# A change to a kernel

A Trainium2 kernel in raw Bass. Each change is traced through the code before it is run; then its result is given, and at the end why.

## The inputs

From the reference program:

~~~python
kernel_name = 'mk_gnn_resnorm_d4_gnn_r8_d2a9d0'
~~~

The reference program's inputs, by name, type and shape:

~~~text
x: float32 [512, 512]
src: int32 [16384]
dst: int32 [16384]
edge_weight: float32 [16384]
L0_gnn_Wqkv: float32 [1536, 512]
L0_gnn_bqkv: float32 [1536]
L0_gnn_Wo: float32 [512, 512]
L0_gnn_bo: float32 [512]
L0_gnn_W1: float32 [512, 512]
L0_gnn_b1: float32 [512]
L0_gnn_g1: float32 [512]
L0_gnn_beta1: float32 [512]
L0_gnn_g2: float32 [512]
L0_gnn_beta2: float32 [512]
L1_gnn_wc: float32 [512, 512]
L1_gnn_wn: float32 [512, 512]
L1_gnn_bias: float32 [512]
L2_gnn_Wq: float32 [512, 512]
L2_gnn_bq: float32 [512]
L2_gnn_Wk: float32 [512, 512]
L2_gnn_bk: float32 [512]
L2_gnn_Wv: float32 [512, 512]
L2_gnn_bv: float32 [512]
L2_gnn_Wo: float32 [512, 512]
L2_gnn_bo: float32 [512]
L2_gnn_W1: float32 [512, 1024]
L2_gnn_b1: float32 [1024]
L2_gnn_W2: float32 [1024, 512]
L2_gnn_b2: float32 [512]
L2_gnn_g1: float32 [512]
L2_gnn_be1: float32 [512]
L2_gnn_g2: float32 [512]
L2_gnn_be2: float32 [512]
L3_gnn_W: float32 [512, 1024]
L3_gnn_b: float32 [512]
~~~

## The kernel

This version passes the check below. Parts that the changes do not touch are left out, as marked.

~~~python
import concourse.bass as bass
from concourse import mybir
from contextlib import ExitStack
FP32 = mybir.dt.float32
BF16 = mybir.dt.bfloat16
FP16 = mybir.dt.float16
I32 = mybir.dt.int32
ALU = mybir.AluOpType
ACT = mybir.ActivationFunctionType
AX = mybir.AxisListType
P = 128
N = 512
D = 512
NB = N // P
H = 8
HD = D // H
# ... lines 17 to 20 left out
NWIN = N // WIN
GI = 4
NI = NG // GI
CH = 2 * GI
CODE = 18
ROWS = CODE + 3
BIT = 16.0
PAIRS = NG // 2
EARLY = 3 * NI // 4
AHEAD = 3
# ... lines 31 to 41 stand in the diff
    order = []
    def add(stage, index, engine):
        order.append(((stage,) + tuple(index), engine))
    for b in range(NB):
        add("QT", (b,), "A")
    for b in range(NB):
        add("KT", (b,), "A")
    for c, names in enumerate(beside_scatter()):
        for name in names:
            add(name[0], name[1:], "A")
        for b in range(NB):
            if c == min(b * NB + NB - 1 + AHEAD, NI - 1):
                add("V", (b,), "A")
# ... lines 55 to 63 left out
    for b in range(NB):
        add("WO", (b,), "D")
    for b in range(NB + 1):
        if b < NB:
            add("HT", (b,), "A")
        if b:
            add("W1", (b - 1,), "D")
    for b in range(NB + 1):
        if b:
            add("BETA", (b - 1,), "A")
        if b < NB:
            add("X1T", (b,), "A")
        if b:
# ... lines 77 to 91 stand in the diff
    for b in range(NB // 2, NB):
        add("WO2", (b,), "D")
    for b in range(NB // 2, NB):
        add("HT2", (b,), "A")
    for f in range(2 * NB):
        add("FT", (f,), "A")
    for b in range(NB):
        add("FF", (b,), "D")
    for b in range(NB + 1):
        if b < NB:
            add("X3T", (b,), "A")
        if b:
            add("Z1", (b - 1,), "D")
# ... lines 105 to 109 left out
ORDER = ring_order()
POS = {name: k for k, (name, _) in enumerate(ORDER)}
EMPTIED = {}
for _k, (_name, _engine) in enumerate(ORDER):
    EMPTIED[_name] = (_engine, 1 + sum(e == _engine for _, e in ORDER[:_k]))
def ring_banks():
    claims = [name for name, _ in ORDER]
    for b in range(NB):
        claims.remove(("V", b))
        claims.insert(claims.index(beside_scatter()[b * NB + AHEAD][0]), ("V", b))
    bank_at, before, last_in, turn, held = {}, {}, {}, 0, None
    for name in claims:
# ... lines 122 to 128 stand in the diff
        last_in[turn % R] = name
        turn += 1
    return bank_at, before
RING_BANK, RING_BEFORE = ring_banks()
VECTORS_0 = ["bv0", "bo0", "b10", "g10", "be10", "g20", "be20"]
VECTORS_2 = ["bv2", "bo2", "b22", "g12", "be12", "g22", "be22"]
def gnn_program(nc, a, out):
    ctx = ExitStack()
    with ctx:
        def sb(name, shape, dt=FP32):
            return ctx.enter_context(nc.sbuf_tensor(name, shape, dt))
        def sem(name):
            return ctx.enter_context(nc.semaphore(name))
        X = sb("X", [P, NB, D])
        HH = sb("HH", [P, NB, D])
        RB = sb("RB", [P, NB, D])
        QB = sb("QB", [P, NB, N])
        KB = sb("KB", [P, NB, N])
        VB = sb("VB", [P, NB, D])
        WA = sb("WA", [P, 4, NB, D])
        XT = WA[:, 3, :, :]
        WB = sb("WB", [P, NB, D])
        WC = sb("WC", [P, NB, D])
        A_SD = sb("A_SD", [P, NB, N])
# ... lines 153 to 167 stand in the diff
        B_DS = WA[:, 1, :, :]
        probsT = [XT, WA[:, 2, :, :]]
        vec = sb("vec", [P, 9, D])
        col = sb("col", [P, 6, NB])
        q0s = sb("q0s", [P, 2, NB])
        ident = sb("ident", [P, P])
        ones_row = sb("ones_row", [1, P])
        eps = sb("eps", [P, 1])
# ... lines 176 to 179 left out
        nmax = sb("nmax", [P, H * NB])
# ... lines 181 to 210 left out
        ident_16 = sb("ident_16", [P, P], BF16)
# ... lines 212 to 229 left out
        bank_all = ctx.enter_context(nc.psum_tensor("banks", [P, 4, 512], FP32))
        bank = [bank_all[:, i, :] for i in range(4)]
        ring_all = ctx.enter_context(nc.psum_tensor("ring", [P, R, 512], FP32))
        ring = [ring_all[:, i, :] for i in range(R)]
        turned_codes = [bank[i].bitcast(BF16) for i in range(2)]
        group_bank = [bank[i][:, 0:NB * 2 * WIN].rearrange("p (k b n) -> p k b n", b=NB, k=2) for i in range(GI)]
        loads = {}
# ... lines 237 to 239 left out
        ring_full = sem("ring_full")
        act_emptied = sem("act_emptied")
        dve_emptied = sem("dve_emptied")
# ... lines 243 to 283 left out
        head_done = sem("head_done")
        out_taken = sem("out_taken")
        stats_ready = sem("stats_ready")
        std_ready = sem("std_ready")
        h_ready = sem("h_ready")
        x_ready = sem("x_ready")
        values_ready = sem("values_ready")
        resid_ready = sem("resid_ready")
# ... lines 292 to 299 stand in the diff
        soft_sum = sem("soft_sum")
# ... lines 301 to 307 stand in the diff
            engine, count = EMPTIED[name]
            eng.wait_ge(act_emptied if engine == "A" else dve_emptied, count)
        def wait_full(eng, name):
# ... lines 311 to 316 stand in the diff
            return w.rearrange("(k p) n -> p k n", p=P)
        all_loads = ["src", "dst", "ew", "wk0", "wv0", "x", "wo0", "w10", "wcn", "bias1", "b3",
                     "col", "wqk2", "wv2", "wo2", "w12a", "w12b", "w22", "w3a", "w3b"] + VECTORS_0 + VECTORS_2
        all_loads += [f"{name}_{k}" for name in ("xT", "wq0") for k in range(NB)]
        for name in all_loads:
            load_sem(name)
        slot = {v: i for i, v in enumerate(VECTORS_0)} | {v: i for i, v in enumerate(VECTORS_2)} | \
            {"bias1": 7, "b3": 8}
        @block.sync
        def _(sp):
            def load(name, dst, src):
                sp.dma_start(dst, src).then_inc(loads[name], 16)
# ... lines 329 to 336 left out
            load("col", col[:, :, :], a["cols"].rearrange("p (g k) -> p g k", k=NB))
            load("wk0", WA[:, 1, :, :], blocks(a["wqkv0"][:, D:2 * D]))
            load("wv0", WA[:, 2, :, :], blocks(a["wqkv0"][:, 2 * D:3 * D]))
            load("bv0", vec[:, slot["bv0"], :], a["bqkv0"][2 * D:3 * D].partition_broadcast(P))
            for v in VECTORS_0[1:] + ["bias1", "b3"]:
                load_vector(v)
            sp.wait_ge(bias_built, 1)
            load("x", X[:, :, :], blocks(a["x"]))
            load("wo0", WB[:, :, :], blocks(a["wo0"]))
            load("w10", WC[:, :, :], blocks(a["w10"]))
            wait_full(sp, ("BD", NB - 1))
            load("w12b", W_SD[:, :, :], blocks(a["w12"][:, D:2 * D]))
            wait_full(sp, ("PT", H - 1, NB - 1))
# ... lines 350 to 357 stand in the diff
            load("wv2", WC[:, :, :], blocks(a["wv2"]))
# ... lines 359 to 365 stand in the diff
            load("w3b", w3[:, 1, :, :], blocks(a["w3"][D:2 * D, :]))
            for b in range(NB):
                sp.wait_ge(h_ready, 2 * NB + b + 1)
                sp.dma_start(out[b * P:(b + 1) * P, :], HH[:, b, :]).then_inc(out_stored, 16)
            sp.wait_ge(out_stored, 16 * NB)
        @block.gpsimd
        def _(pool):
            steps = [0]
            def link(ins):
                steps[0] += 1
                ins.then_inc(pool_step, 1)
                pool.wait_ge(pool_step, steps[0])
# ... lines 378 to 394 left out
            pool.tensor_copy(ident_16[:, :], ident[:, :]).then_inc(consts, 1)
# ... lines 396 to 403 left out
            for c in range(2, EARLY):
                pool.tensor_tensor(src_hot_of(c),
                                   iota_2[:, :, :].rearrange("p (q n) j -> p q n j", q=1).broadcast_to([P, GI, P, 2]),
                                   lo_key[:, c * CH:(c + 1) * CH].rearrange("p (q n j) -> p q n j", n=1, j=2).broadcast_to(
                                       [P, GI, P, 2]), ALU.subtract).then_inc(key_distance, 1)
            pool.memset(A_SD[:, :, :], 0.0).then_inc(zeroed, 1)
            link(pool.memset(W_SD[:, :, :], NEG))
            for b in range(NB):
                pool.affine_select(out=W_SD[:, b, :], in_=W_SD[:, b, :], compare_op=ALU.not_equal, fill=0.0,
                                   base=b * P, pattern=[[-1, N]], channel_multiplier=1).then_inc(diag_set, 1)
# ... lines 414 to 431 left out
            for b in range(NB):
                wait_emptied(pool, ("V", b))
                pool.tensor_tensor(VB[:, b, :], VB[:, b, :], vec[:, slot["bv0"], :], ALU.add).then_inc(values_ready, 1)
            def resid(out_, x_, vector):
                pool.tensor_tensor(out_, x_, vec[:, slot[vector], :], ALU.add).then_inc(resid_ready, 1)
            def keep_input(w):
# ... lines 438 to 440 left out
                for block_ in blocks_:
                    pool.tensor_tensor(block_, block_, ident[:, :].rearrange("p (k n) -> p k n", k=1).broadcast_to(
# ... lines 443 to 445 left out
            keep_input(WC[:, :, :])
            pool.wait_ge(loads["x"], 16)
            pool.wait_ge(loads["bo0"], 16)
            pool.wait_ge(loads["be20"], 16)
            pool.wait_ge(row_max, H * NB)
            for b in range(NB):
                resid(RB[:, b, :], X[:, b, :], "bo0")
            for b in range(NB):
# ... lines 454 to 467 stand in the diff
                e, t = sT[:, u % 4, :, :], sum_tree[:, u % 2, :, :]
# ... lines 469 to 474 stand in the diff
                resid(RB[:, b, :], HH[:, b, :], "b22")
            pool.wait_ge(loads["be22"], 16)
            for b in range(NB):
                resid(VB[:, b, :], X[:, b, :], "be22")
            pool.wait_ge(loads["w3a"], 16)
            keep_input(w3[:, 0, :, :])
        @block.scalar
        def _(act):
            act.wait_ge(consts, 1)
            act.wait_ge(pads_cleared, 2)
            for code, k, value in ((code_l, CODE, 1.0), (code_l, CODE + 2, 1.0), (code_r, CODE + 1, 1.0),
                                   (code_r, CODE + 2, -CODE * BIT * BIT)):
                act.activation(code[:, :, k], ident[:, :], ACT.Copy, bias=value, scale=0.0).then_inc(code_column, 1)
            act.wait_ge(bits_ready, 1)
            act.activation(code_r[:, :, 0:CODE], bits_i[:, :, 0:CODE], ACT.Copy, bias=-BIT,
                           scale=2.0 * BIT).then_inc(code_ready, 1)
            act.wait_ge(loads["col"], 16)
            act.activation(q0s[:, 0, :], col[:, 0, :], ACT.Copy, scale=SCALE).then_inc(act_step, 1)
            act.activation(q0s[:, 1, :], col[:, 2, :], ACT.Copy, scale=SCALE).then_inc(act_step, 1)
            act.wait_ge(act_step, 2)
            def evac(name, dst, bias=None, scale=1.0, func=ACT.Identity, src=None):
                wait_full(act, name)
                src = bank_of(name)[:, :] if src is None else src(bank_of(name))
                if bias is None:
                    ins = act.activation(dst, src, ACT.Copy, scale=scale)
                else:
                    ins = act.activation(dst, src, func, bias=bias, scale=scale)
                ins.then_inc(act_emptied, 1)
            def turned(name, dst, b):
                evac(name, dst[:, :, b * P:(b + 1) * P], src=lambda t: t[:, :].rearrange("p (k n) -> p k n", k=NB))
            n_std = [0]
            def std():
                act.wait_ge(stats_ready, n_std[0] + 1)
                k = n_std[0] % STAT_SLOTS
                act.activation(sd[:, k, :], mv[:, k, 1:2], ACT.Sqrt, bias=eps[:, :]).then_inc(std_ready, 1)
                n_std[0] += 1
# ... lines 511 to 513 left out
            for r in range(4):
                act.wait_ge(codes_turned, 2 * r + 2)
                act.activation(rows_r[:, r * 1024:(r + 1) * 1024], turned_codes[1], ACT.Copy).then_inc(rows_r_ready, 1)
            for b in range(NB):
                evac(("QT", b), QB[:, b, :], bias=q0s[:, 0, b:b + 1], scale=SCALE)
            def early_hots(c):
# ... lines 520 to 522 left out
                act.activation(src_hot_of(c), src_hot_of(c), ACT.Relu, bias=1.0, scale=-1.0).then_inc(early_ready, 1)
# ... lines 524 to 528 left out
            def widen(slot_, hot_, ready, lap):
# ... lines 530 to 532 left out
                act.activation(src_wide[:, slot_, :, :, :], hot_,
                               ACT.Copy).then_inc(src_wide_ready, 1)
# ... lines 535 to 541 left out
            def take_counts(g, q):
                act.wait_ge(group_full, g + 1)
                act.wait_ge(group_added, g + 1)
                act.activation(cnt_g[:, q, :, :], group_bank[q][:, 0, :, :], ACT.Copy).then_inc(count_ready, 1)
# ... lines 546 to 591 left out
            for b in range(NB):
                turned(("HT", b), XT, b)
                norms_ahead(b + 1, 1)
            for _ in range(NB):
                std()
            turned(("X1T", 0), XT, 0)
            std()
            std()
            for b in range(1, NB + 1):
                evac(("BETA", b - 1), KB[:, b - 1, :])
                if b < NB:
                    turned(("X1T", b), XT, b)
                if b == 1:
                    std()
# ... lines 606 to 619 stand in the diff
            act.preload_act_table_set("natural_log_exp_and_others")
            def invert(u):
                act.wait_ge(soft_sum, u + 1)
                act.activation(sum_tree[:, u % 2, 3, :], sum_tree[:, u % 2, 0, :], ACT.Ln).then_inc(log_ready, 1)
                act.wait_ge(log_ready, u + 1)
                act.activation(sum_tree[:, u % 2, 3, :], sum_tree[:, u % 2, 3, :], ACT.Exp,
                               scale=-1.0).then_inc(inverse_ready, 1)
            def take_out(half):
                n = slice(half * UN, (half + 1) * UN)
                for i in range(2):
                    act.wait_ge(out_full, NB + 2 * half + i + 1)
                    act.activation(XT[:, 2 * i:2 * i + 2, n], bank[2 * half + i].rearrange("p (j n) -> p j n", n=UN),
                                   ACT.Copy).then_inc(out_taken, 1)
            def rectified(f, half, src):
                act.activation(FT[:, f, half * UN:(half + 1) * UN], src, ACT.Relu,
                               bias=col[:, 4 + f // NB, f % NB:f % NB + 1]).then_inc(
                                   act_emptied if half else side_evacuated, 1)
# ... lines 637 to 649 stand in the diff
            for _ in range(3):
                std()
            for b in range(NB // 2):
                act.wait_ge(side_full, 2 + b + 1)
                act.activation(XT[:, :, b * P:(b + 1) * P], bank[b].rearrange("p (k n) -> p k n", k=NB),
                               ACT.Copy).then_inc(side_evacuated, 1)
            std()
            for f in range(2 * NB):
                act.wait_ge(side_full, 4 + f + 1)
                rectified(f, 0, bank[f % 2][:, 0:UN])
            for b in range(NB // 2, NB):
                turned(("HT2", b), XT, b)
# ... lines 662 to 677 left out
        def _(dve):
            steps = [0]
            def link(ins):
                steps[0] += 1
                ins.then_inc(dve_step, 1)
                dve.wait_ge(dve_step, steps[0])
# ... lines 684 to 688 left out
            dve.tensor_reduce(mm[:, 0:1], nat[:, 1, :], AX.X, ALU.min).then_inc(tile_ranges, 1)
            dve.tensor_reduce(mm[:, 1:2], nat[:, 1, :], AX.X, ALU.max).then_inc(tile_ranges, 1)
# ... lines 691 to 696 left out
            for k in range(CODE):
                last = dve.tensor_scalar(bits_i[:, :, k].rearrange("p (t i) -> p t i", i=4),
                                         key_i.rearrange("p (i t) -> p t i", i=4), k, 1, ALU.logical_shift_right,
                                         ALU.bitwise_and)
            last.then_inc(bits_ready, 1)
# ... lines 702 to 740 left out
            dve.tensor_scalar(wide_i[:, :], base_row[:, NG:NG + 1], float(WIN - 1), None,
                              ALU.is_gt).then_inc(base_ready, 1)
# ... lines 743 to 750 left out
            def src_hots(slot_, keys):
                hot(src_hot[:, slot_, :, :, :], keys).then_inc(src_hot_ready, 1)
            def dst_hots(slot_, keys):
                hot(dst_hot[:, slot_, :, :, :], keys).then_inc(dst_hot_ready, GI)
            def weight_hots(slot_, weights, count):
                dve.wait_ge(dst_hot_ready, count * GI)
                dve.tensor_tensor(weight_hot[:, slot_, :, :, :], dst_hot[:, slot_, :, :, :],
                                  weights.rearrange("p (q n j) -> p q n j", n=1, j=2).broadcast_to([P, GI, P, 2]),
                                  ALU.mult).then_inc(weight_hot_ready, GI)
            def dst_part(c, q):
                keys = column_key[:, c * CH + 2 * q:c * CH + 2 * q + 2]
                dve.tensor_tensor(dst_hot[:, c % 2, q, :, :], iota_2[:, :, :],
                                  keys.rearrange("p (n j) -> p n j", n=1).broadcast_to([P, P, 2]),
                                  ALU.is_equal).then_inc(dst_hot_ready, 1)
            def weight_part(c, q):
                weights = last_weight[:, c * CH + 2 * q:c * CH + 2 * q + 2]
                dve.wait_ge(dst_hot_ready, c * GI + q + 1)
                dve.tensor_tensor(weight_hot[:, c % 2, q, :, :], dst_hot[:, c % 2, q, :, :],
                                  weights.rearrange("p (n j) -> p n j", n=1).broadcast_to([P, P, 2]),
                                  ALU.mult).then_inc(weight_hot_ready, 1)
# ... lines 771 to 775 left out
            for p in range(PAIRS):
                dve.wait_ge(pair_full, p + 1)
                dve.tensor_reduce(later_of[:, 2 * (p % 2):2 * (p % 2) + 2, p // 2, :],
                                  bank_all[:, p % 2 * 2:p % 2 * 2 + 2, 0:3 * P].rearrange("p r (c e) -> p r c e", e=P),
                                  AX.X, ALU.max).then_inc(pair_taken, 1)
# ... lines 781 to 793 left out
            def clear(g, q, base):
# ... lines 795 to 797 left out
                dve.scalar_tensor_tensor(out=win, in0=group_bank[q][:, 0, :, :], scalar=0.0, in1=win,
                                         op0=ALU.is_equal, op1=ALU.mult).then_inc(bias_cleared, 1)
# ... lines 800 to 826 left out
            with dve.Else():
                dve.tensor_copy(dst_rel, dstT).then_inc(rebuild_step, 1)
                with dve.Fori(0, NWIN) as w:
# ... lines 830 to 832 left out
                    dve.scalar_tensor_tensor(out=in_window, in0=dst_rel, scalar=float(WIN), in1=in_window,
                                             op0=ALU.is_lt, op1=ALU.mult).then_inc(rebuild_step, 1)
# ... lines 835 to 837 left out
                    dve.tensor_tensor(window_key, window_key, in_window, ALU.mult).then_inc(rebuild_step, 1)
                    dve.wait_ge(rebuild_step, w * 6 + 5)
                    dve.tensor_scalar(column_key, window_key, 1.0, None, ALU.subtract).then_inc(rebuild_step, 1)
# ... lines 841 to 850 left out
                    dve.tensor_scalar(dst_rel, dst_rel, float(WIN), None, ALU.subtract).then_inc(rebuild_step, 1)
            dve.engine_nop().then_inc(bias_built, 1)
            def row_least(h, b):
                k = h * NB + b
                dve.tensor_tensor_reduce(out=probs[:, k, :], in0=probs[:, k, :], in1=B_DS[:, b, :],
                                         scale=-1.0, scalar=3.0e38, op0=ALU.add, op1=ALU.min,
                                         accum_out=nmax[:, k:k + 1]).then_inc(row_max, 1)
            wait_emptied(dve, ("S", H - 1, NB - 1))
            for b in range(NB):
                if b % 2:
                    wait_full(dve, ("BD", b))
                    dve.tensor_copy(B_DS[:, b, :], bank_of(("BD", b))[:, :]).then_inc(dve_emptied, 1)
                wait_emptied(dve, ("BD", b))
                row_least(0, b)
            for h in range(H):
                for b in range(NB):
                    if h + 1 < H:
                        row_least(h + 1, b)
                    if b % 2:
# ... lines 870 to 872 left out
                        dve.tensor_copy(probsT[h % 2][:, :, b * P:(b + 1) * P],
                                        bank_of(("PT", h, b))[:, :].rearrange("p (k n) -> p k n", k=NB)
                                        ).then_inc(dve_emptied, 1)
                if 2 <= h < 2 + NB:
                    wait_full(dve, ("AD", h - 2))
                    dve.tensor_copy(A_DS[:, h - 2, :], bank_of(("AD", h - 2))[:, :]).then_inc(dve_emptied, 1)
                if h == H - 2:
                    dve.wait_ge(count_built, 1)
                    dve.tensor_reduce(cnt_s[:, :], A_SD[:, :, :], AX.X, ALU.add).then_inc(degree_ready, 1)
                    wait_emptied(dve, ("AD", NB - 1))
                    dve.tensor_reduce(cnt_d[:, :], A_DS[:, :, :], AX.X, ALU.add).then_inc(degree_ready, 1)
# ... lines 884 to 887 left out
            dve.wait_ge(exp_done, H * NB)
            link(dve.reciprocal(inverse_sums[:, :], row_sums[:, :]))
            by_row = inverse_sums[:, :].rearrange("p (h b) -> p b h", b=NB)
            for b in range(NB):
                dve.wait_ge(out_full, b + 1)
                dve.tensor_tensor(HH[:, b, :].rearrange("p (h d) -> p h d", h=H),
                                  bank[b][:, :].rearrange("p (h d) -> p h d", h=H),
                                  by_row[:, b, :].rearrange("p (h d) -> p h d", d=1).broadcast_to([P, H, HD]),
                                  ALU.mult).then_inc(out_taken, 1)
# ... lines 897 to 905 left out
            def moments(spread):
                done, k = spread
                dve.wait_ge(dve_step, done)
# ... lines 909 to 927 left out
            def take(name, dst, resid):
                wait_full(dve, name)
                dve.tensor_tensor(dst, bank_of(name)[:, :], resid, ALU.add).then_inc(dve_emptied, 1)
            def take_scaled(name, dst, scale, resid):
                wait_full(dve, name)
                dve.scalar_tensor_tensor(out=dst, in0=bank_of(name)[:, :], scalar=scale, in1=resid, op0=ALU.mult,
                                         op1=ALU.add).then_inc(dve_emptied, 1)
            def take_side(b):
                dve.wait_ge(side_full, b + 1)
                dve.tensor_tensor(HH[:, b, :], bank[b], RB[:, b, :], ALU.add).then_inc(side_taken, 1)
            def affine_norms(name, resids, gain, shift, first=0, end=NB, side=False):
                taken = [None] * NB
                for b in range(first, end + 1):
# ... lines 941 to 960 left out
                    if b > first:
                        scaled(HH[:, b - 1, :], HH[:, b - 1, :], shift, r, c).then_inc(h_ready, 1)
            def double_norms_in_turn(name, resids, shifts, gain):
                for b in range(NB):
# ... lines 965 to 974 left out
                    normed(X[:, b, :], X[:, b, :], q).then_inc(x_ready, 1)
            def double_norms(name, bias, shifts, gain):
                inner, outer = [None] * NB, [None] * NB
                for b in range(NB + 2):
# ... lines 979 to 984 left out
                    if b >= 2:
                        normed(X[:, b - 2, :], X[:, b - 2, :], q).then_inc(x_ready, 1)
# ... lines 987 to 1001 left out
            def plain_norms(name, scales, dst, done):
                taken = [None] * NB
                for b in range(NB + 1):
# ... lines 1005 to 1008 left out
                    if b < NB:
                        wait_emptied(dve, (name, b))
                        spread = spread_of(HH[:, b, :])
                    if b:
                        normed(dst[:, b - 1, :], HH[:, b - 1, :], r).then_inc(done, 1)
                    if b < NB:
                        taken[b] = moments(spread)
            for v in ("g10", "be10", "g20"):
                dve.wait_ge(loads[v], 16)
            affine_norms("WO", 0, "g10", vec[:, slot["be10"], :])
            dve.wait_ge(loads["b10"], 16)
            double_norms("W1", "b10", NB, "g20")
            dve.wait_ge(loads["bias1"], 16)
            for b in range(NB):
# ... lines 1023 to 1035 stand in the diff
                                       ALU.max))
                if 4 <= u < NU - 1:
# ... lines 1038 to 1054 stand in the diff
                if u >= 2:
                    weigh(u - 2)
            dve.wait_ge(soft_exp, NU)
            e, t = sT[:, (NU - 1) % 4, :, :], sum_tree[:, (NU - 1) % 2, :, :]
            link(dve.tensor_tensor(t, e[:, 0:4, :], e[:, 4:8, :], ALU.add))
            link(dve.tensor_tensor(t[:, 0:2, :], t[:, 0:2, :], t[:, 2:4, :], ALU.add))
            dve.wait_ge(soft_sum, NU - 1)
            dve.tensor_tensor(t[:, 0, :], t[:, 0, :], t[:, 1, :], ALU.add).then_inc(soft_sum, 1)
# ... lines 1063 to 1075 left out
        def _(pe):
            def claim(name):
                if RING_BEFORE[name]:
                    wait_emptied(pe, RING_BEFORE[name])
                return bank_of(name)
            def product(name, lhs, rhs_, n_k=NB):
                t = claim(name)
                for k in range(n_k):
                    last = nc.tensor.matmul(t[:, :], lhs(k), rhs_(k), start=(k == 0), stop=(k == n_k - 1))
                last.then_inc(ring_full, 1)
            def turn(name, block_of):
                t = claim(name)
                for k in range(NB):
                    last = nc.tensor.transpose(t[:, k * P:(k + 1) * P], block_of(k), ident[:, :])
                last.then_inc(ring_full, 1)
            def cols(t, k, b):
                return t[:, k, b * P:(b + 1) * P]
# ... lines 1093 to 1095 left out
            for k in range(3):
                last = nc.tensor.transpose(bank[2][:, k * P:(k + 1) * P], nat[:, k, :], ident[:, :])
            last.then_inc(edges_turned, 1)
            pe.wait_ge(tile_ranges, 2)
            for k in range(2):
                last = nc.tensor.matmul(bank[3][0:1, k * P:(k + 1) * P], mm[:, k:k + 1], ident[:, :], start=True,
                                        stop=True)
            last.then_inc(ranges_turned, 1)
            def turn_codes(r):
                for i, (code, taken) in enumerate(((code_l, rows_l_ready), (code_r, rows_r_ready))):
# ... lines 1106 to 1108 left out
                    for t in range(8):
                        last = nc.tensor.transpose(turned_codes[i][:, t * P:(t + 1) * P], by_tile[:, r * 8 + t, :],
                                                   ident_16[:, :])
                    last.then_inc(codes_turned, 1)
            def query_part(k, b):
                t = claim(("QT", b))
                last = nc.tensor.matmul(t[:, :], cols(WA[:, 0, :, :], k, b), XT[:, k, :], start=(k == 0),
                                        stop=(k == NB - 1))
                if k == NB - 1:
                    last.then_inc(ring_full, 1)
# ... lines 1119 to 1143 left out
            def compare(p):
# ... lines 1145 to 1153 left out
                for i in range(2):
                    part = slice((p % 2 * 2 + i) * 32, (p % 2 * 2 + i + 1) * 32)
                    last = nc.tensor.matmul(bank[p % 2 * 2 + i][:, 2 * P:3 * P], rows_l[part, e + P:e + 2 * P],
                                            rows_r[part, e + P:e + 2 * P], start=True, stop=True)
                last.then_inc(pair_full, 1)
            for b in range(NB):
                t = claim(("KT", b))
                for k in range(NB):
                    last = nc.tensor.matmul(t[:, :], cols(WA[:, 1, :, :], k, b), XT[:, k, :], start=(k == 0),
                                            stop=(k == NB - 1))
                    if k == NB - 1:
                        last.then_inc(ring_full, 1)
# ... lines 1166 to 1169 left out
            def beside(c):
                for name in beside_scatter()[c]:
                    h, b = name[1:]
                    r = slice((h % 2) * HD, (h % 2 + 1) * HD)
                    nc.tensor.matmul(claim(name)[:, :], QB[r, h // 2, b * P:(b + 1) * P], KB[r, h // 2, :],
                                     start=True, stop=True).then_inc(ring_full, 1)
# ... lines 1176 to 1179 left out
            def group(g, q, slot_, hot_):
# ... lines 1181 to 1185 left out
                for j in range(2):
                    last = nc.tensor.matmul(weights, src_wide[:, slot_, q, :, j], weight_hot[:, slot_, q, :, j],
                                            start=False, stop=(j == 1), skip_group_check=True)
                last.then_inc(group_full, 1)
            def value_pass(c):
                b, k = c // NB, c % NB
                t = claim(("V", b)) if k == 0 else bank_of(("V", b))
                last = nc.tensor.matmul(t[:, :], cols(XT, k, b), WA[:, 2, k, :], start=(k == 0), stop=(k == NB - 1))
                if k == NB - 1:
                    last.then_inc(ring_full, 1)
# ... lines 1196 to 1224 left out
            for h in range(H + 1):
# ... lines 1226 to 1235 left out
                if g == 0:
                    pe.wait_ge(values_ready, NB)
                wait_emptied(pe, ("PT", g, NB - 2))
                wait_emptied(pe, ("PT", g, NB - 1))
                for b in range(NB):
                    for m in range(NB):
                        last = nc.tensor.matmul(bank[b][:, g * HD:(g + 1) * HD],
                                                probsT[g % 2][:, m, b * P:(b + 1) * P],
                                                VB[:, m, g * HD:(g + 1) * HD], start=(m == 0), stop=(m == NB - 1))
                    if g == H - 1:
                        last.then_inc(out_full, 1)
                if g < H - 1:
                    last.then_inc(head_done, 1)
# ... lines 1249 to 1264 left out
            for b in range(NB + 1):
                if b:
                    wait_emptied(pe, ("X1T", b - 1))
                    product(("BETA", b - 1), lambda k: cols(XT, k, b - 1), lambda k: wcn[:, 1, k, :])
                if b < NB:
                    pe.wait_ge(x_ready, b + 1)
                    turn(("X1T", b), lambda k: cols(X, b, k))
                if b == 1:
                    pe.wait_ge(input_kept, 4)
                if b:
                    product(("ALPHA", b - 1), lambda k: cols(XT, k, b - 1), lambda k: wcn[:, 0, k, :])
# ... lines 1276 to 1335 stand in the diff
                if b == 0:
                    pe.wait_ge(out_taken, NB + 2)
                for k in range(NB):
                    last = nc.tensor.matmul(bank[b], cols(XT, k, b), WB[:, k, :], start=(k == 0), stop=(k == NB - 1))
                last.then_inc(side_full, 1)
            def hidden(f, half, t):
                w1 = WC if f < NB else W_SD
                for k in range(NB):
# ... lines 1344 to 1362 stand in the diff
                heads_out(u)
            for b in range(NB // 2, NB):
                if b == NB // 2:
                    pe.wait_ge(out_taken, 2 * NB)
                product(("WO2", b), lambda k: cols(XT, k, b), lambda k: WB[:, k, :])
            for b in range(NB // 2):
                pe.wait_ge(side_taken, b + 1)
                pe.wait_ge(h_ready, NB + b + 1)
                for k in range(NB):
                    last = nc.tensor.transpose(bank[b][:, k * P:(k + 1) * P], cols(HH, b, k), ident[:, :])
                last.then_inc(side_full, 1)
# ... lines 1374 to 1391 left out
            for b in range(NB + 1):
                if b < NB:
                    pe.wait_ge(x_ready, 2 * NB + b + 1)
# ... lines 1395 to 1404 left out
def kernel(x, src, dst, edge_weight, L0_gnn_Wqkv, L0_gnn_bqkv, L0_gnn_Wo, L0_gnn_bo, L0_gnn_W1, L0_gnn_b1,
# ... lines 1406 to 1411 left out
    def turned(w):
        return np.ascontiguousarray(np.asarray(w).T)
# ... lines 1414 to 1434 left out
~~~

## The check

Each version is built for the chip and then run in the instruction-level simulator with its race detector on. The run must end, and the outputs must be finite and agree with the reference within bounds. A version can fail by a data race, a semaphore race, a deadlock, NaN or inf, wrong values, a read of memory that it has not written, or a refusal by the build. The simulator fills memory that was never written with NaN and refuses most reads of bytes that still belong to an earlier tile.

## Change 1, to the kernel above

~~~diff
--- before.py
+++ after.py
@@ -31,11 +31,18 @@
 NEG = -1000000000.0
 EPS = 1e-05
 SCALE = HD ** -0.5
+ABSORBING = 2.0 ** 120
 R = 4
 NU = 2 * NB
 UN = N // 2
 STAT_SLOTS = 4
 UNIT_HEADS = [0, 2, 1, 3, 4, 6, 5, 7]
+LATER_TURNED = {1: 2, 2: 3}
+INSIDE = [[("K", 1), ("Q", 0)], [("K", 2), ("Q", 1)], [("K", 3), ("V", 0)], [("Q", 2), ("Q", 3), ("V", 1)],
+          [("V", 2)], [("V", 3)], [], []]
+INSIDE_BANK = {("K", 1): 0, ("Q", 0): 2, ("K", 2): 1, ("Q", 1): 3, ("K", 3): 0, ("V", 0): 1, ("Q", 2): 2, ("Q", 3): 3,
+               ("V", 1): 2, ("V", 2): 3, ("V", 3): 2}
+INSIDE_ORDER = [name for names in INSIDE for name in names]
 def beside_scatter():
     return [[("S", 2 * (c // NB), c % NB), ("S", 2 * (c // NB) + 1, c % NB)] for c in range(NI)]
 def ring_order():
@@ -77,15 +84,13 @@
             add("ALPHA", (b - 1,), "D")
     for b in range(NB):
         add("SUM", (b,), "D")
-    for b in range(NB + 1):
-        if b < NB:
-            add("X2T", (b,), "A")
-        if b:
-            add("V2", (b - 1,), "D")
-    for b in range(NB):
-        add("KT2", (b,), "A")
+    for b in range(NB // 2):
+        add("X2T", (b,), "A")
+    add("KT2", (0,), "A")
     for b in range(NB):
         add("QT2", (b,), "A")
+        if b in LATER_TURNED:
+            add("X2T", (LATER_TURNED[b],), "A")
     for u in range(NU):
         for p in range(H // 2):
             add("ST", (u, p), "D")
@@ -122,7 +127,7 @@
         if name[0] == "S":
             turn += turn % R == held
         elif name[0] != "V":
-            turn = POS[name]
+            turn = POS[name] - (POS[("ST", 0, 0)] if POS[name] >= POS[("ST", 0, 0)] else 0)
         bank_at[name] = turn % R
         held = turn % R if name[0] == "V" else held if name[0] == "S" else None
         before[name] = last_in.get(turn % R)
@@ -153,15 +158,14 @@
         W_SD = sb("W_SD", [P, NB, N])
         G = sb("G", [P, E_])
         probs = G[:, :].rearrange("p (k n) -> p k n", n=N)
-        wk2 = G[:, 0:2048].rearrange("p (k n) -> p k n", k=NB)
+        wk2 = WA[:, 2, :, :]
         wq2 = WA[:, 1, :, :]
         wcn = G[:, 8192:12288].rearrange("p (w k n) -> p w k n", w=2, k=NB)
         w22 = G[:, 12288:16384].rearrange("p (k n) -> p k n", k=2 * NB)
         sT = G[:, 0:8192].rearrange("p (s h n) -> p s h n", s=4, h=H)
         top = G[:, 8192:8448]
         sum_tree = G[:, 9216:11264].rearrange("p (s h n) -> p s h n", s=2, h=4)
-        share = G[:, 11264:11520]
-        NADJ = HH
+        MASK = HH[:, 0:2, :].rearrange("p b n -> p (b n)").bitcast(BF16).rearrange("p (b n) -> p b n", n=N)
         FT = WA[:, 1:3, :, :].rearrange("p w f n -> p (w f) n")
         w3 = G[:, 0:4096].rearrange("p (w k n) -> p w k n", w=2, k=NB)
         A_DS = WA[:, 0, :, :]
@@ -292,8 +296,8 @@
         input_kept = sem("input_kept")
         degree_ready = sem("degree_ready")
         soft_exp = sem("soft_exp")
-        query_full = sem("query_full")
-        query_taken = sem("query_taken")
+        inside_full = sem("inside_full")
+        inside_taken = sem("inside_taken")
         side_full = sem("side_full")
         side_taken = sem("side_taken")
         side_evacuated = sem("side_evacuated")
@@ -301,7 +305,7 @@
         soft_ready = sem("soft_ready")
         log_ready = sem("log_ready")
         inverse_ready = sem("inverse_ready")
-        notadj_ready = sem("notadj_ready")
+        mask_ready = sem("mask_ready")
         out_stored = sem("out_stored")
         block = ctx.enter_context(nc.Block())
         def wait_emptied(eng, name):
@@ -311,6 +315,8 @@
             eng.wait_ge(ring_full, POS[name] + 1)
         def bank_of(name):
             return ring[RING_BANK[name]]
+        def inside_at(name):
+            return INSIDE_ORDER.index(name) + 1
         def src_hot_at(c):
             return (early_ready, c + 1) if c < EARLY else (src_hot_ready, c + 1 - EARLY)
         def blocks(w):
@@ -350,8 +356,8 @@
             sp.dma_start(wcn[:, 1, :, :], blocks(a["wn"])).then_inc(loads["wcn"], 16)
             sp.dma_start(wcn[:, 0, :, :], blocks(a["wc"])).then_inc(loads["wcn"], 16)
             sp.dma_start(wq2, blocks(a["wq2"])).then_inc(loads["wqk2"], 16)
+            wait_full(sp, ("WO", NB - 1))
             sp.dma_start(wk2, blocks(a["wk2"])).then_inc(loads["wqk2"], 16)
-            wait_full(sp, ("WO", NB - 1))
             load("wo2", WB[:, :, :], blocks(a["wo2"]))
             load("w22", w22, a["w22"].rearrange("(k p) n -> p k n", p=P))
             wait_full(sp, ("W1", NB - 1))
@@ -359,7 +365,7 @@
             sp.wait_ge(x_ready, NB)
             for v in VECTORS_2:
                 load_vector(v)
-            wait_full(sp, ("V2", NB - 1))
+            sp.wait_ge(inside_full, inside_at(("V", NB - 1)))
             load("w12a", WC[:, :, :], blocks(a["w12"][:, 0:D]))
             sp.wait_ge(out_full, 2 * NB)
             load("w3a", w3[:, 0, :, :], blocks(a["w3"][0:D, :]))
@@ -454,14 +460,21 @@
                 resid(QB[:, b, :], X[:, b, :], "be20")
             pool.wait_ge(loads["wcn"], 32)
             keep_input(wcn[:, 0, :, :])
+            pool.wait_ge(x_ready, NB + 2)
+            for b in range(NB):
+                pool.tensor_scalar(MASK[:, b, :], A_DS[:, b, :], 0.0, ABSORBING, ALU.is_equal,
+                                   ALU.mult).then_inc(mask_ready, 1)
             pool.wait_ge(loads["bo2"], 16)
-            for b in range(NB):
-                pool.wait_ge(x_ready, NB + b + 1)
+            pool.wait_ge(x_ready, 2 * NB)
+            for b in range(NB):
                 resid(RB[:, b, :], X[:, b, :], "bo2")
-            for b in range(NB):
-                pool.tensor_scalar(NADJ[:, b, :], A_DS[:, b, :], 0.0, 1.0 / H, ALU.is_equal,
-                                   ALU.mult).then_inc(notadj_ready, 1)
+            def add_values(m):
+                pool.wait_ge(inside_taken, inside_at(("V", m)))
+                pool.tensor_tensor(VB[:, m, :], VB[:, m, :], vec[:, slot["bv2"], :], ALU.add).then_inc(values_ready, 1)
+            pool.wait_ge(loads["bv2"], 16)
             for u in range(NU - 1):
+                if 4 <= u < 6:
+                    add_values(u - 2)
                 pool.wait_ge(soft_exp, u + 1)
                 if u >= 2:
                     pool.wait_ge(soft_ready, u - 1)
@@ -469,6 +482,8 @@
                 link(pool.tensor_tensor(t, e[:, 0:4, :], e[:, 4:8, :], ALU.add))
                 link(pool.tensor_tensor(t[:, 0:2, :], t[:, 0:2, :], t[:, 2:4, :], ALU.add))
                 pool.tensor_tensor(t[:, 0, :], t[:, 0, :], t[:, 1, :], ALU.add).then_inc(soft_sum, 1)
+                if 2 <= u < 4:
+                    add_values(u - 2)
             pool.wait_ge(loads["b22"], 16)
             pool.wait_ge(h_ready, 2 * NB)
             for b in range(NB):
@@ -606,14 +621,31 @@
                     std()
             for _ in range(NB - 1):
                 std()
-            for b in range(NB):
-                turned(("X2T", b), XT, b)
-                if b == 0:
-                    std()
-            for b in range(NB):
-                evac(("KT2", b), KB[:, b, :], bias=col[:, 3, b:b + 1])
+            def take_keys(t, m, done):
+                for b in range(NB):
+                    last = act.activation(KB[:, b, m * P:(m + 1) * P], t[:, b * P:(b + 1) * P], ACT.Identity,
+                                          bias=col[:, 3, b:b + 1])
+                last.then_inc(done, 1)
+            def take_inside(name):
+                kind, i = name
+                t = bank[INSIDE_BANK[name]]
+                act.wait_ge(inside_full, inside_at(name))
+                if kind == "K":
+                    take_keys(t, i, inside_taken)
+                elif kind == "Q":
+                    act.activation(QB[:, i, UN:N], t[:, 0:UN], ACT.Identity, bias=q0s[:, 1, i:i + 1],
+                                   scale=SCALE).then_inc(inside_taken, 1)
+                else:
+                    act.activation(VB[:, i, :], t, ACT.Copy).then_inc(inside_taken, 1)
+            turned(("X2T", 0), XT, 0)
+            std()
+            turned(("X2T", 1), XT, 1)
+            wait_full(act, ("KT2", 0))
+            take_keys(bank_of(("KT2", 0)), 0, act_emptied)
             for b in range(NB):
                 evac(("QT2", b), QB[:, b, 0:UN], bias=q0s[:, 1, b:b + 1], scale=SCALE, src=lambda t: t[:, 0:UN])
+                if b in LATER_TURNED:
+                    turned(("X2T", LATER_TURNED[b]), XT, LATER_TURNED[b])
             def exp2(u):
                 wait_emptied(act, ("ST", u, H // 2 - 1))
                 act.activation(sT[:, u % 4, :, :], sT[:, u % 4, :, :], ACT.Exp).then_inc(soft_exp, 1)
@@ -637,13 +669,14 @@
             for u in range(NU):
                 if u == NU - 1:
                     take_out(0)
+                ahead = 2 if u == NB - 1 else 1
+                for name in INSIDE[u][:ahead]:
+                    take_inside(name)
                 exp2(u)
-                if u < NB:
-                    act.wait_ge(query_full, u + 1)
-                    act.activation(QB[:, u, UN:N], bank[2 + u % 2][:, 0:UN], ACT.Identity, bias=q0s[:, 1, u:u + 1],
-                                   scale=SCALE).then_inc(query_taken, 1)
                 if u:
                     invert(u - 1)
+                for name in INSIDE[u][ahead:]:
+                    take_inside(name)
             invert(NU - 1)
             act.preload_act_table_set("sqrt_and_others")
             take_out(1)
@@ -1023,13 +1056,6 @@
                 take(("ALPHA", b), RB[:, b, :], vec[:, slot["bias1"], :])
             wait_emptied(dve, ("ALPHA", NB - 1))
             plain_norms("SUM", rc[:, 0, :], X, x_ready)
-            dve.wait_ge(loads["bv2"], 16)
-            for b in range(NB):
-                wait_full(dve, ("V2", b))
-                dve.tensor_tensor(VB[:, b, :], bank_of(("V2", b))[:, :], vec[:, slot["bv2"], :],
-                                  ALU.add).then_inc(dve_emptied, 1)
-            def edges_of(u):
-                return A_DS[:, u % NB, u // NB * UN:(u // NB + 1) * UN]
             def center(u):
                 wait_full(dve, ("ST", u, H // 2 - 1))
                 link(dve.tensor_reduce(top, ring_all[:, :, :].rearrange("p r (i n) -> p n (r i)", n=UN), AX.X,
@@ -1038,17 +1064,17 @@
                     dve.wait_ge(head_done, H - 1 + u - 3)
                 if u == NU - 1:
                     dve.wait_ge(out_full, NB + 2)
-                dve.tensor_tensor(sT[:, u % 4, :, :], ring_all[:, :, :].rearrange("p r (i n) -> p (r i) n", n=UN),
-                                  top.rearrange("p (h n) -> p h n", h=1).broadcast_to([P, H, UN]),
-                                  ALU.subtract).then_inc(dve_emptied, H // 2)
+                for r in range(0, R, 2):
+                    dve.tensor_tensor(sT[:, u % 4, 2 * r:2 * r + 4, :],
+                                      ring_all[:, r:r + 2, :].rearrange("p r (i n) -> p (r i) n", n=UN),
+                                      top.rearrange("p (h n) -> p h n", h=1).broadcast_to([P, H // 2, UN]),
+                                      ALU.subtract).then_inc(dve_emptied, 2)
                 wait_emptied(dve, ("ST", u, H // 2 - 1))
             def weigh(u):
                 e = sT[:, u % 4, :, :]
                 dve.wait_ge(inverse_ready, u + 1)
-                link(dve.scalar_tensor_tensor(out=share, in0=edges_of(u), scalar=0.0, in1=sum_tree[:, u % 2, 3, :],
-                                              op0=ALU.is_gt, op1=ALU.mult))
-                dve.tensor_tensor(e, e, share.rearrange("p (h n) -> p h n", h=1).broadcast_to([P, H, UN]),
-                                  ALU.mult).then_inc(soft_ready, 1)
+                dve.tensor_tensor(e, e, sum_tree[:, u % 2, 3, :].rearrange("p (h n) -> p h n", h=1).broadcast_to(
+                    [P, H, UN]), ALU.mult).then_inc(soft_ready, 1)
                 dve.wait_ge(soft_ready, u + 1)
             for u in range(NU):
                 center(u)
@@ -1276,60 +1302,75 @@
             wait_emptied(pe, ("BETA", NB - 1))
             for b in range(NB):
                 product(("SUM", b), lambda k: cols(A_DS, k, b), lambda k: KB[:, k, :])
+            def turn_x2(b):
+                pe.wait_ge(x_ready, NB + b + 1)
+                turn(("X2T", b), lambda k: cols(X, b, k))
+            def keys(t, m):
+                for b in range(NB):
+                    for k in range(NB):
+                        last = nc.tensor.matmul(t[:, b * P:(b + 1) * P], cols(wk2, k, b), cols(XT, k, m),
+                                                start=(k == 0), stop=(k == NB - 1), skip_group_check=True)
+                return last
+            def queries(t, b, half):
+                for k in range(NB):
+                    last = nc.tensor.matmul(t[:, 0:UN], cols(wq2, k, b), XT[:, k, half * UN:(half + 1) * UN],
+                                            start=(k == 0), stop=(k == NB - 1))
+                return last
+            def values(t, m):
+                for k in range(NB):
+                    last = nc.tensor.matmul(t, cols(XT, k, m), WC[:, k, :], start=(k == 0), stop=(k == NB - 1))
+                return last
+            def inside(name):
+                kind, i = name
+                at = INSIDE_ORDER.index(name)
+                for earlier in INSIDE_ORDER[:at]:
+                    if INSIDE_BANK[earlier] == INSIDE_BANK[name]:
+                        pe.wait_ge(inside_taken, inside_at(earlier))
+                t = bank[INSIDE_BANK[name]]
+                last = keys(t, i) if kind == "K" else queries(t, i, 1) if kind == "Q" else values(t, i)
+                last.then_inc(inside_full, 1)
+            for b in range(NB // 2):
+                turn_x2(b)
             pe.wait_ge(loads["wqk2"], 32)
+            wait_emptied(pe, ("X2T", 0))
+            keys(claim(("KT2", 0)), 0).then_inc(ring_full, 1)
+            wait_emptied(pe, ("X2T", 1))
+            for b in range(NB):
+                queries(claim(("QT2", b)), b, 0).then_inc(ring_full, 1)
+                if b in LATER_TURNED:
+                    turn_x2(LATER_TURNED[b])
             pe.wait_ge(loads["wv2"], 16)
-            for b in range(NB + 1):
-                if b < NB:
-                    pe.wait_ge(x_ready, NB + b + 1)
-                    turn(("X2T", b), lambda k: cols(X, b, k))
-                if b:
-                    wait_emptied(pe, ("X2T", b - 1))
-                    product(("V2", b - 1), lambda k: cols(XT, k, b - 1), lambda k: WC[:, k, :])
-            for b in range(NB):
-                product(("KT2", b), lambda k: cols(wk2, k, b), lambda k: XT[:, k, :])
-            for b in range(NB):
-                t = claim(("QT2", b))
-                for k in range(NB):
-                    last = nc.tensor.matmul(t[:, 0:UN], cols(wq2, k, b), XT[:, k, 0:UN], start=(k == 0),
-                                            stop=(k == NB - 1))
-                last.then_inc(ring_full, 1)
-            def later_queries(b):
-                if b >= 2:
-                    pe.wait_ge(query_taken, b - 1)
-                for k in range(NB):
-                    last = nc.tensor.matmul(bank[2 + b % 2][:, 0:UN], cols(wq2, k, b), XT[:, k, UN:N], start=(k == 0),
-                                            stop=(k == NB - 1))
-                last.then_inc(query_full, 1)
             def out_of(j, half):
                 return bank[2 * half + j // 2][:, j % 2 * UN:(j % 2 + 1) * UN]
-            def others_out(u):
-                m, half = u % NB, u // NB
-                wait_emptied(pe, ("V2", m))
-                pe.wait_ge(notadj_ready, m + 1)
-                for j in range(H // 2):
-                    nc.tensor.matmul(out_of(j, half), cols(VB, m, j), NADJ[:, m, half * UN:(half + 1) * UN],
-                                     start=(m == 0 and j % 2 == 0), stop=False, skip_group_check=True)
             def heads_out(u):
                 m, half = u % NB, u // NB
+                pe.wait_ge(values_ready, NB + m + 1)
                 pe.wait_ge(soft_ready, u + 1)
                 for h in range(H):
                     last = nc.tensor.matmul(out_of(h // 2, half)[h % 2 * HD:(h % 2 + 1) * HD, :],
                                             VB[:, m, h * HD:(h + 1) * HD], sT[:, u % 4, UNIT_HEADS.index(h), :],
-                                            start=False, stop=(m == NB - 1), skip_group_check=True)
+                                            start=(m == 0 and h // 2 % 2 == 0), stop=(m == NB - 1),
+                                            skip_group_check=True)
                     if m == NB - 1 and h % 4 == 3:
                         last.then_inc(out_full, 1)
                 if m < NB - 1:
                     last.then_inc(head_done, 1)
             def scores(u):
                 m, n = u % NB, slice(u // NB * UN, (u // NB + 1) * UN)
+                pe.wait_ge(mask_ready, m + 1)
                 for p in range(0, H // 2, 2):
                     pair = [claim(("ST", u, p)), claim(("ST", u, p + 1))]
+                    for t in pair:
+                        nc.tensor.matmul(t.rearrange("p (i n) -> p i n", n=UN), ident_16[:, :],
+                                         MASK[:, m, n].rearrange("p (i n) -> p i n", i=1).broadcast_to([P, 2, UN]),
+                                         start=True, stop=False, skip_group_check=True)
                     for i in range(2):
                         for j, t in enumerate(pair):
                             h = UNIT_HEADS[2 * (p + j) + i]
                             r = slice((h % 2) * HD, (h % 2 + 1) * HD)
                             last = nc.tensor.matmul(t[:, i * UN:(i + 1) * UN], KB[r, h // 2, m * P:(m + 1) * P],
-                                                    QB[r, h // 2, n], start=True, stop=True)
+                                                    QB[r, h // 2, n], start=False, stop=True,
+                                                    skip_group_check=True)
                             if i == 1:
                                 last.then_inc(ring_full, 1)
             def side_product(b):
@@ -1344,19 +1385,24 @@
                     last = nc.tensor.matmul(t, cols(w1, k, f % NB), XT[:, k, half * UN:(half + 1) * UN], start=(k == 0),
                                             stop=(k == NB - 1))
                 last.then_inc(ring_full if half else side_full, 1)
-            wait_emptied(pe, ("KT2", NB - 1))
+            wait_emptied(pe, ("KT2", 0))
             wait_emptied(pe, ("QT2", NB - 1))
             for u in range(NU):
+                if 1 <= u < NB:
+                    pe.wait_ge(inside_taken, inside_at(("K", u)))
                 if u == NB:
-                    pe.wait_ge(query_taken, NB)
+                    pe.wait_ge(inside_taken, inside_at(("Q", NB - 1)))
                 scores(u)
-                others_out(u)
-                if u < NB:
-                    later_queries(u)
+                if u == 0:
+                    wait_emptied(pe, ("X2T", NB - 1))
                 if u == NU - 1:
                     pe.wait_ge(loads["wo2"], 16)
                     side_product(0)
-                if u >= 3:
+                for name in INSIDE[u]:
+                    if name == ("V", 1):
+                        heads_out(0)
+                    inside(name)
+                if u >= 4:
                     heads_out(u - 3)
             side_product(1)
             for u in range(NU - 3, NU):
~~~

### Trace

1. Hunks in order.
   - Constants: ABSORBING, LATER_TURNED, INSIDE, INSIDE_BANK, INSIDE_ORDER.
   - Ring order: V2 and KT2 1..3 leave; X2T 2 and 3 move between the QT2 entries. Ring banks count again from ST(0,0).
   - Memory: wk2 moves from G to WA[:,2]; share goes; NADJ becomes MASK, bf16 in HH blocks 0 and 1.
   - Semaphores: query_* become inside_*; notadj_ready becomes mask_ready.
   - sync: wk2 waits for WO; w12a waits for the last inside V.
   - Pool: mask build and bv2 additions. Scalar: take_keys, take_inside. Vector: V2 and share leave, centre splits in two. PE: turn_x2, keys, inside, mask matmuls; others_out leaves.

2. Do the ring orders agree? ring_order gives X2T0, X2T1, KT2_0, QT2_0, QT2_1, X2T2, QT2_2, X2T3, QT2_3. PE issues turn_x2(0), (1), keys, queries 0, 1, turn 2, queries 2, turn 3, queries 3. Scalar takes X2T0, X2T1, `take_keys(bank_of(("KT2", 0)), 0, act_emptied)`, then QT2 with X2T2 after b=1 and X2T3 after b=2. Each claim gives one ring_full and one act_emptied, so the counts in POS and EMPTIED hold.

3. Does centre find the right banks? ST(u,p) has turn 4u+p, hence bank p. The first subtraction reads ring 0:2 into sT 0:4 and adds 2, emptying p=0,1; the second reads 2:4 into 4:8. PE may refill banks 0 and 1 during the second, in other banks, and the reduction over all four is linked before. Each u still adds 4. At the seam, `before[name] = last_in.get(turn % R)` finds the last real user of a bank whatever the jump.

4. Is wk2's new home free? WA[:,2] is probsT[1], last read by PE in head 7. `wait_full(sp, ("WO", NB - 1))` now stands before the DMA; WO is later on PE, and matmuls complete in program order as the Trainium skill's TensorE page states. FT overwrites WA[:,1:3] only in the feed-forward, after the last keys and queries. Both wqk2 DMAs are waited for together at 32. No conflict.

5. Is HH free for MASK? Pool waits for x_ready NB+2. plain_norms increments x_ready after normed(X[b-1], HH[b-1]), so blocks 0 and 1 have been read. Size: 2×512 fp32 gives 2048 bf16, which is 4×512. The next printed writer is take_side, after side_full, which side_product(0) raises after scores(7) on PE; the mask's last read has then finished. scores waits for `mask_ready, m + 1`. The body of spread_of is left out, but its printed call reads block b before normed(b).

6. Is a positive mask right? Softmax is across heads: top is the maximum over (r i). Where A_DS is zero every head gets 2^120 plus a small score, which fp32 rounds to 2^120. The difference is 0, exp 1, and the inverse sum gives 1/8, the old NADJ value. Elsewhere the mask is 0 and the score is untouched. 2^120 is exact in bf16 and finite in fp32, and identity times zero adds nothing. This replaces is_gt and others_out exactly, with A_DS[:, m, n] in the same orientation.

7. Accumulation in the score banks. The mask matmul with start=True covers 512 columns and 128 partitions, so every bit is set; the head matmuls with start=False add. Row tiles: for p=0, bank 0 gets heads 0 and 2 (rows 0–63), bank 1 heads 1 and 3 (rows 64–127); p=2 has 4, 6 and 5, 7. No bank sees both 64-row tiles. The 128-row mask matmul uses all row groups, so a following head matmul in the same bank shares rows with it and cannot run beside it as a separate row tile.

8. heads_out flags. At m=0, start is true for h=0,1 (bank 0) and 4,5 (bank 1), on different quadrants. h=2,3 and 6,7 find cleared bits and overwrite. Later m accumulate. Nothing else may use these banks in between, so the inside banks are the next question.

9. Inside banks by hand.
   - u=0: K1 bank 0, Q0 bank 2. u=1: K2 bank 1, Q1 bank 3.
   - u=2: K3 bank 0 after K1 taken, V0 bank 1 after K2 taken.
   - u=3: Q2 bank 2, Q3 bank 3, then heads_out(0) into banks 0 and 1, then V1 bank 2.
   - u=4: V2 bank 3. u=5: V3 bank 2.
   heads_out(0) waits for values_ready NB+1, which follows V0's evacuation and so K3's, scalar being in order. heads_out(4), at u=7, enters banks 2 and 3 after heads_out(3) required V3 added. Banks are separated.

10. Could the waits form a cycle? Scalar at u=0: K1, exp2(0), Q0. PE scores(1) needs K1. u=1: K2, exp2, invert(0), Q1. u=2: K3, exp2, invert(1), V0. u=3: Q2, Q3, exp2(3), invert(2), V1. V1 needs heads_out(0): weigh(0), on vector after center(2), needs invert(0); values_ready NB+1 needs Pool's add after sum(2), which needs exp2(2). invert(2) needs sum(2), earlier on Pool. scores(4) needs Q3 (count 8), taken before exp2(3).
   center(4) waits for heads_out(0), and center(5) for heads_out(1), issued after scores(4), with weigh(1) done in u=3 and V1's add after sum(3). Pool adds V2 before sum(4); scalar takes V2 before exp2(4), and PE issues V2 before heads_out(1). V3 likewise at u=5. At u=7 take_out(0) needs heads_out(3), issued at u=6. No cycle.

11. Operand readiness. K1 and Q0 follow `wait_emptied(pe, ("X2T", NB - 1))`; KT2_0 needs only X2T0, QT2 X2T0 and 1. scores(u) waits for K u. KB and QB writes go to columns that running scores do not read. VB's scalar write and Pool add are ordered by inside_taken, and PE by values_ready. take_out writes XT after V3 was taken. w12a overwrites WC after inside_full for V3.

12. Remaining slots. weigh now reads sum_tree slot 3 directly; Pool reuses that slot only after `pool.wait_ge(soft_ready, u - 1)`, and the last unit follows weigh(5) on vector. sT slots: center(6) waits for head 2, center(7) for out_full NB+2. heads_out runs 0 at u=3, then 1..4, then 5..7: each once. Pool touches SBUF only; its bf16 output is in SBUF.

13. No fault found. The riskiest access is the mask in HH, closed by `pool.wait_ge(x_ready, NB + 2)` before and PE order ahead of side_full after; next is heads_out(0) in banks 0 and 1, closed by `pe.wait_ge(values_ready, NB + m + 1)`. The forecast is a pass, with left-out helper bodies as the remaining doubt.

Verdict before the run: it passes the check (chance of passing: 87 in 100).

### Result

The version passed the check. It also gave the right result on a Trainium2 chip.

## Why change 1 passed

A near version failed with a data race:

~~~text
PsumBankConflict: PSUM bank conflict (core 0): PE WRITE(ring) and the earlier DVE READ(ring) both use PSUM bank 6, partitions 0-31, and nothing orders them: the earlier instruction is DVE instruction #532 and engine PE is only synchronized with DVE instructions through #531.
Prior Instruction I-3293 : DVE TensorTensor out=[dt.float32@G_set+1024:[[16384, 128], [1, 1024]]] in=[dt.float32@ring_set+1024:[[2048, 128], [1, 1024]], dt.float32@G_set+8192:[[16384, 128], [0, 4], [1, 256]]] op=AluOpType.subtract  update:S[dve_emptied]+=2
[cut]
~~~

From that version to this one:

~~~diff
--- before.py
+++ after.py
@@ -128,5 +128,5 @@
             turn += turn % R == held
         elif name[0] != "V":
-            turn = POS[name]
+            turn = POS[name] - (POS[("ST", 0, 0)] if POS[name] >= POS[("ST", 0, 0)] else 0)
         bank_at[name] = turn % R
         held = turn % R if name[0] == "V" else held if name[0] == "S" else None
~~~

The easiest place to break is the split of `center`. One subtraction over four ring banks became two: `ring_all[:, r:r + 2, :]`, each adding 2 to `dve_emptied`. EMPTIED counts by p, so the first +2 releases ST(u,0) and ST(u,1). That is safe only if they lie in ring banks 0 and 1.

The line that makes it so is `turn = POS[name] - (POS[("ST", 0, 0)] if POS[name] >= POS[("ST", 0, 0)] else 0)`: ST(u,p) gets turn 4u+p, hence bank p.

The near version had `turn = POS[name]`. Its message blames DVE #532, the second subtraction (`ring_set+1024`, ring banks 2 and 3). PE writes PSUM bank 6, which is ring bank 2, synchronized only through #531, likely the first subtraction.

This change removes seven ring entries (four V2, three KT2), so ST(0,0) moves by one modulo 4. It stood at bank 0 before: the old `center` copied ring bank r into sT slots 2r and 2r+1, and `heads_out` took slot `UNIT_HEADS.index(h)`, which gives the right heads only if ST(u,p) is in bank p, and that kernel passed. So in the near version p=1 lands in bank 2: freed by the first count, still read by the second instruction. That fits the message. The same shift would also have put heads into the wrong sT slots (not run).

The rule, that a count must cover the banks its instruction read, comes from the code and the message.

The trace in hindsight. The forecast was right. Step 3 decided it: ST(u,p) in bank p, the first subtraction releasing p=0 and p=1, the second p=2 and p=3, 2+2=4 per unit. It did not quote the new subtraction in `ring_banks`, which is what makes bank p true, and step 13 ranked the mask in HH as riskiest instead.

The "exactly" of step 6 is too strong: the new 1/8 comes from Ln and Exp in `invert`, which the tables only approximate, where the old one was a constant. Recounted: inside_taken reaches 8 at Q3, heads_out runs 0 at u=3, 1 to 4 at u=4 to 7, then 5 to 7.

Step 5 leaned on the unprinted body of spread_of. The run settles that doubt, the mask arithmetic and the absence of a wait cycle for the simulator; the chip run gave the right result too.

To carry over. When one instruction that empties several ring banks is split into parts with partial counts, check that the ring order places the entries each count releases in exactly the banks that part reads, and recount the offset after entries are removed.
